# PSUM banks for the row projection widened from two to four, the normalise and sigmoid chains paired, and the last two blocks peeled with an earlier epilogue schedule

A Trainium2 kernel in raw Bass, reviewed for correctness before it was run.

## The reference

~~~python
import numpy as np
import jax
import jax.numpy as jnp
def _softmax(x, axis=-1):
    return jax.nn.softmax(x, axis=axis)
def _gelu(x):
    return jax.nn.gelu(x, approximate=True)
def _silu(x):
    return jax.nn.silu(x)
def _sigmoid(x):
    return jax.nn.sigmoid(x)
def _layernorm(x, axis=-1, eps=1e-5):
    m = jnp.mean(x, axis=axis, keepdims=True)
    v = jnp.var(x, axis=axis, keepdims=True)
    return (x - m) / jnp.sqrt(v + eps)
def _scatter_add(tgt, idx, src, axis=0):
    return tgt.at[idx].add(src)
def _segment_sum(src, seg, n):
    return jax.ops.segment_sum(src, seg, n)
kernel_name = 'mk_adj_preln_d1_adj_256_972561'
def setup_inputs(seed: int = 0):
    np.random.seed(seed)
    _w = jnp.asarray
    def _rec_inputs():
        import jax
        import jax.numpy as jnp
        _gk = jax.random.key(seed)
        x = -0.0005207 + 1.001 * jax.random.normal(jax.random.fold_in(_gk, 1), (8192, 256), jnp.float32)
        _a = jax.random.bernoulli(jax.random.fold_in(_gk, 2), 0.000976562, (8192, 8192))
        adj = _a.astype(jnp.int32)
        return x, adj
    x, adj = _rec_inputs()
    def _L0_gnn_setup():
        import jax, jax.numpy as jnp
        import numpy as np
        MIN_NORM = 1e-15
        EPS = 1e-07
        MASK_FILL = -9000000000000000.0
        def logmap0(x, c):
            K = 1.0 / c
            sqrtK = K ** 0.5
            y = x[:, 1:]
            y_norm = jnp.clip(jnp.linalg.norm(y, axis=-1, keepdims=True), MIN_NORM)
            theta = jnp.clip(x[:, :1] / sqrtK, 1.0 + EPS)
            res = sqrtK * jnp.arccosh(theta) * y / y_norm
            return jnp.concatenate([jnp.zeros_like(x[:, :1]), res], axis=1)
        def proj(x, c):
            K = 1.0 / c
            y = x[:, 1:]
            x0 = jnp.sqrt(K + jnp.sum(y * y, axis=-1, keepdims=True))
            return jnp.concatenate([x0, y], axis=1)
        def expmap0(u, c):
            K = 1.0 / c
            sqrtK = K ** 0.5
            x = u[:, 1:]
            x_norm = jnp.clip(jnp.linalg.norm(x, axis=-1, keepdims=True), MIN_NORM)
            theta = x_norm / sqrtK
            res = jnp.concatenate([sqrtK * jnp.cosh(theta), sqrtK * jnp.sinh(theta) * x / x_norm], axis=1)
            return proj(res, c)
        key = jax.random.key(seed)
        k1, k2, k3, k4, k5 = jax.random.split(key, 5)
        N, D_in, D_out = (8192, 256, 256)
        x = jax.random.normal(k1, (N, D_in), dtype=jnp.float32)
        adj = jax.random.randint(k2, (N, N), 0, 2, dtype=jnp.int32)
        W_gcn = jax.random.normal(k3, (D_in - 1, D_out - 1), dtype=jnp.float32)
        std_w = 1.414 * (2.0 / (D_out + D_out)) ** 0.5
        W_att = jax.random.normal(k4, (D_out, D_out), dtype=jnp.float32) * std_w
        std_a = 1.414 * (2.0 / (2 * D_out + 1)) ** 0.5
        a_att = jax.random.normal(k5, (2 * D_out, 1), dtype=jnp.float32) * std_a
        return {'x': x, 'adj': adj, 'k': 1, 'W_gcn': W_gcn, 'W_att': W_att, 'a_att': a_att}
    _L0_gnn_all = _L0_gnn_setup()
    _L0_gnn_in = {k: v for k, v in _L0_gnn_all.items() if k in ('W_gcn', 'W_att', 'a_att', )}
    del _L0_gnn_all
    return {
        "x": x,
        "adj": adj,
        "L0_gnn_W_gcn": _L0_gnn_in["W_gcn"],
        "L0_gnn_W_att": _L0_gnn_in["W_att"],
        "L0_gnn_a_att": _L0_gnn_in["a_att"],
    }
def reference(x, adj, L0_gnn_W_gcn, L0_gnn_W_att, L0_gnn_a_att):
    import jax
    import jax.numpy as jnp
    def _L0_gnn_ref(x, adj, k, W_gcn, W_att, a_att):
        import jax, jax.numpy as jnp
        import numpy as np
        MIN_NORM = 1e-15
        EPS = 1e-07
        MASK_FILL = -9000000000000000.0
        def logmap0(x, c):
            K = 1.0 / c
            sqrtK = K ** 0.5
            y = x[:, 1:]
            y_norm = jnp.clip(jnp.linalg.norm(y, axis=-1, keepdims=True), MIN_NORM)
            theta = jnp.clip(x[:, :1] / sqrtK, 1.0 + EPS)
            res = sqrtK * jnp.arccosh(theta) * y / y_norm
            return jnp.concatenate([jnp.zeros_like(x[:, :1]), res], axis=1)
        def proj(x, c):
            K = 1.0 / c
            y = x[:, 1:]
            x0 = jnp.sqrt(K + jnp.sum(y * y, axis=-1, keepdims=True))
            return jnp.concatenate([x0, y], axis=1)
        def expmap0(u, c):
            K = 1.0 / c
            sqrtK = K ** 0.5
            x = u[:, 1:]
            x_norm = jnp.clip(jnp.linalg.norm(x, axis=-1, keepdims=True), MIN_NORM)
            theta = x_norm / sqrtK
            res = jnp.concatenate([sqrtK * jnp.cosh(theta), sqrtK * jnp.sinh(theta) * x / x_norm], axis=1)
            return proj(res, c)
        c = float(k)
        N = x.shape[0]
        logx = logmap0(x, c)
        Wx = logx[:, 1:] @ W_gcn
        tmp = jnp.concatenate([jnp.zeros((N, 1), x.dtype), Wx], axis=1)
        fun7 = proj(expmap0(tmp, c), c)
        h_in = logmap0(fun7, c)
        h = h_in @ W_att
        F_ = h.shape[1]
        e = h @ a_att[:F_] + (h @ a_att[F_:]).T
        att = jnp.where(adj > 0, e, MASK_FILL)
        att = jax.nn.softmax(att, axis=1)
        h_prime = att @ h
        emb = jax.nn.elu(h_prime)
        emb = proj(emb, c)
        out = expmap0(jax.nn.sigmoid(logmap0(emb, c)), c)
        return out
    h = jnp.maximum(_layernorm(x, axis=-1), 0.0)
    x = x + _L0_gnn_ref(h, adj, 1, L0_gnn_W_gcn, L0_gnn_W_att, L0_gnn_a_att)
    return x
_drawn_inputs = setup_inputs
def setup_inputs(seed=0):
    import zlib
    import numpy as np
    out = dict(_drawn_inputs(seed))
    spreads = {}
    factors = {}
    for name, (base, spread) in spreads.items():
        noise = np.random.default_rng([zlib.crc32(name.encode()), seed]).standard_normal(out[name].shape)
        drawn = base * np.exp(spread * noise) if base else spread * noise
        out[name] = jnp.asarray(drawn.astype(out[name].dtype))
    for name, factor in factors.items():
        out[name] = (out[name] * factor).astype(out[name].dtype)
    return out
~~~

## The kernel before

This version passed the check below.

Parts that the change does not touch are left out, as marked.

~~~python
import math
from contextlib import ExitStack
import concourse.bass as bass
from concourse import mybir
ALU = mybir.AluOpType
ACT = mybir.ActivationFunctionType
AX = mybir.AxisListType
F32 = mybir.dt.float32
BF16 = mybir.dt.bfloat16
F16 = mybir.dt.float16
U32 = mybir.dt.uint32
I32 = mybir.dt.int32
P = 128
QUAD = 4
B32 = P // QUAD
LN_EPS = 1e-5
NORM_FLOOR2 = 1e-30
THETA_MIN = 1.0 + 2.0 ** -23
ACOSH_MIN = math.acosh(THETA_MIN)
EXP_MASK = 0x7F800000
BETA = 2.0 ** -14
WIDE_T = 64.0
WIDE_NORM = 1024.0
MASK_FILL = -2.0 ** 53
SQRT_MAGIC = float(0x1FBD1DF5)
def after(eng, sem, value):
    if not (isinstance(value, int) and value <= 0):
        eng.wait_ge(sem, value)
class Chain:
    def __init__(self, eng, sem, base):
        self.eng, self.sem, self.base, self.n = eng, sem, base, 0
    def __call__(self, ins):
        ins.then_inc(self.sem, 1)
        self.n += 1
        self.settle()
    def go(self, ins):
        ins.then_inc(self.sem, 1)
        self.n += 1
    def settle(self):
        self.eng.wait_ge(self.sem, self.base + self.n)
def gnn_kernel(nc, x, adj, w_gcn, w_att, a_att, out):
    N, D = x.shape
    DH = D // P
    NQ = N // QUAD
    TILES = N // P
    PAIRS = TILES // 2
    CHUNKS = 8
    CT = TILES // CHUNKS
    CP = CT // 2
    IB = 512
    BLOCKS = N // IB
    G32 = IB // B32
    QTR = 4
    QN = NQ // QTR
    UNITS = 2 * QTR
    UT = TILES // UNITS
    UM = UT // 2
    SLOTS = 2 * UT
    RT = IB // P
    with ExitStack() as ctx:
        def sb(name, shape, dt):
            return ctx.enter_context(nc.sbuf_tensor(name, shape, dt))
        def pb(name, shape, dt=F32):
            return ctx.enter_context(nc.psum_tensor(name, shape, dt))
        def sem(name):
            return ctx.enter_context(nc.semaphore(name))
        xz = sb("xz", [P, TILES * D], F32)
        xz_t = xz[:, :].rearrange("p (t d) -> p t d", d=D)
        LOADF = G32 * QN // 2
        NRAW = 2
# ... lines 71 to 93 left out
        diag = sb("diag", [P, DH, P], F32)
        hmean = sb("hmean", [P, D], F32)
        junk_v = sb("junk_v", [P, 2, D], F32)
        junk_a = sb("junk_a", [P, D], F32)
        st = sb("st", [P, CT, 6], F32)
        c16 = sb("c16", [P, 8, CT], F32)
        s64 = sb("s64", [P, 16, TILES], F32)
        (rstd, nbias, q0, ny2, n2, c_, n_, a_, r_, w_, beta, gs, gr, tv, tmp64, tmp65) = [s64[:, i, :] for i in range(16)]
        sc = sb("sc", [P, 16], F32)
        e8 = sb("e8", [P, 16, 8], F32)
        h32 = gbuf[:, :].bitcast(F32).rearrange("p (t d) -> p t d", d=D)
        wide = ms[:, :, :].bitcast(F32)
        fill, logit, best, top_row = [wide[:, 2 * i:2 * i + 2, :].rearrange("p a b -> p (a b)") for i in range(4)]
        weight = [wide[:, 2 * i:2 * i + 2, :].rearrange("p a b -> p (a b)") for i in (4, 5)]
        diag_top = wide[:, 12:14, :].rearrange("p a b -> p (a b)")
        acc = [[pb(f"acc{b}{h}", [P, IB]) for h in range(DH)] for b in range(2)]
        hp = [pb(f"hp{i}", [P, 512]) for i in range(2)]
        pm = pb("pm", [P, 512])
        pm2 = pb("pm2", [P, 512])
        hTp = [acc[0][i] for i in range(2)]
        zp = [acc[1][i] for i in range(2)]
        consts_set = sem("consts_set")
        ident_cleared = sem("ident_cleared")
        weights_loaded = sem("weights_loaded")
        x_loaded = [sem(f"x_loaded{c}") for c in range(CHUNKS)]
        prep_ready = sem("prep_ready")
        prep_multiplied = sem("prep_multiplied")
        var_ready = sem("var_ready")
# ... lines 122 to 164 left out
        projected = sem("projected")
        hp_read = sem("hp_read")
        neg_ready = sem("neg_ready")
        exp_ready = sem("exp_ready")
        elu_ready = sem("elu_ready")
# ... lines 170 to 175 left out
        cosh_ready = sem("cosh_ready")
        rows_ready = sem("rows_ready")
        xt_loaded = [sem(f"xt_loaded{i}") for i in range(2)]
        stored = [sem(f"stored{i}") for i in range(2)]
        x_nodes = x.rearrange("(a m w e) d -> a w m (e d)", a=QUAD, w=B32, e=2)
        x_rows = x.rearrange("(b k p) d -> b p k d", k=RT, p=P)
        out_rows = out.rearrange("(b k p) d -> b p k d", k=RT, p=P)
        adj_v = adj.rearrange("(b g i) (a n) -> b a i g n", g=G32, i=B32, a=QUAD)
        VCH = 10
        N_NORM, N_ROOT, N_SCALE, N_SIG, N_FIN = 16, 12, 2, 2 * 4 + 11, 4
        block = ctx.enter_context(nc.Block())
        @block.sync
        def _(sp):
            def load_x(c):
                for a in range(QUAD):
                    dst = xz_t[a * B32:(a + 1) * B32, bass.ts(c, CT), :]
                    sp.dma_start(dst.rearrange("p (m e) d -> p m (e d)", e=2),
                                 x_nodes[a, :, bass.ts(c, CP), :]).then_inc(x_loaded[c], 16)
            load_x(0)
            sp.wait_ge(consts_set, 4)
            sp.dma_start(wg[1:P, 0, 0:D - 1], w_gcn[0:P - 1, :]).then_inc(weights_loaded, 16)
            sp.dma_start(wg[:, 1, 0:D - 1], w_gcn[P - 1:D - 1, :]).then_inc(weights_loaded, 16)
            sp.dma_start(wa[:, 0, 0:D], w_att[1:P + 1, :]).then_inc(weights_loaded, 16)
            sp.dma_start(wa[0:P - 1, 1, 0:D], w_att[P + 1:D, :]).then_inc(weights_loaded, 16)
            sp.dma_start(a2b[:, :], a_att[D:2 * D, :].rearrange("d o -> o d").to_broadcast([P, D])).then_inc(weights_loaded, 16)
            for c in range(1, CHUNKS):
# ... lines 202 to 209 left out
            with sp.If(is_wide == 0):
# ... lines 211 to 220 left out
                for b in range(2):
                    sp.wait_ge(stored[b], 16 * (BLOCKS // 2))
            with sp.Else():
                sp.wait_ge(wide_free, 1)
# ... lines 225 to 229 left out
                store_rows(BLOCKS - 1, 0)
                sp.wait_ge(stored[0], 16 * BLOCKS)
        @block.gpsimd
        def _(pool):
# ... lines 234 to 245 left out
            for q in range(NRAW):
                pool.wait_ge(adj_loaded[q], 16 * QUAD)
                pool.tensor_scalar(raw[q], raw[q], 0.0, None, ALU.is_gt).then_inc(is_set, 1)
            pool.wait_ge(flag_ready, 1)
            is_wide = pool.value_load(wide_flag[0:1, 0:1])
# ... lines 251 to 264 left out
        def _(act):
# ... lines 266 to 275 left out
            def h_square(n, k):
                act.wait_ge(h_ready, 2 * n + 2)
                for t in (2 * n, 2 * n + 1):
                    after(act, a_step, t)
                    act.activation(junk_a[:, 0:D - 1], hb[k % 2][:, t % 2, 1:D], ACT.Square,
                                   accum_out=ny2[:, t:t + 1]).then_inc(a_step, 1)
            def hT_copy(n, k):
                act.wait_ge(h_transposed, n + 1)
                after(act, z_multiplied, n - 1)
                act.activation(hT[k % 2], hTp[k % 2][:, :].rearrange("p (h e j) -> p h e j", h=DH, e=2),
                               ACT.Copy).then_inc(hT_copied, 1)
            def node_chunk(c, last=False):
                for k in range(CP):
                    n = c * CP + k
# ... lines 290 to 296 left out
                    if k == 2 and last:
                        act.wait_ge(node_v, 1)
                        act.activation(tmp64, tmp64, ACT.Sqrt).then_inc(node_a, 1)
                    hT_copy(n, k)
# ... lines 301 to 303 left out
            for c in range(CHUNKS):
                node_chunk(c, last=(c == CHUNKS - 1))
            act.wait_ge(node_v, 2)
            act.activation(c_, c_, ACT.Ln).then_inc(node_a, 1)
            act.wait_ge(node_v, 3)
            act.activation(ny2, ny2, ACT.Sqrt).then_inc(node_a, 1)
            act.wait_ge(node_v, 4)
            act.activation(n_, n2, ACT.Sqrt).then_inc(node_a, 1)
            act.wait_ge(node_v, 7)
            act.activation(w_, tv, ACT.Exp, bias=sc[:, 4:5]).then_inc(node_a, 1)
            def scale_unit(ib, u):
# ... lines 315 to 319 left out
                for j in range(UT):
                    src = mv[:, j // 2, :, :].rearrange("p g (i e) -> p (g i) e", e=2)[:, :, j % 2]
                    act.activation(ms[:, (u % 2) * UT + j, :], src, ACT.Copy,
                                   scale=beta[:, u * UT + j:u * UT + j + 1]).then_inc(scaled, 1)
            def exp_rows(j, b):
                for k in range(RT):
                    act.wait_ge(neg_ready, j * RT + (k + 1))
                    act.activation(erow[b][:, k, :], erow[b][:, k, :], ACT.Exp).then_inc(exp_ready, 1)
            def square_rows(j, b, serial=False):
                for k in range(RT):
                    act.wait_ge(elu_ready, j * RT + (k + 1))
                    if not (serial and k == 0):
                        after(act, elu_squared, j * RT + k)
                    act.activation(junk_a[:, 0:D - 1], hrow[:, k, 1:D], ACT.Square,
                                   accum_out=e8[:, 0, k:k + 1]).then_inc(elu_squared, 1)
            def ln_rows(j, b):
                act.wait_ge(ln_arg, j + 1)
                act.activation(e8[:, 5, 0:RT], e8[:, 5, 0:RT], ACT.Ln).then_inc(ln_ready, 1)
            def tanh_rows(j, b):
                act.wait_ge(scale_ready, j + 1)
                for k in range(RT):
                    act.activation(erow[b][:, k, :], hrow[:, k, :], ACT.Tanh,
                                   scale=e8[:, 6, k:k + 1]).then_inc(tanh_ready, 1)
            def cosh_rows(j, b):
                act.wait_ge(norm_ready, j + 1)
                act.activation(e8[:, 10, 0:RT], e8[:, 8, 0:RT], ACT.Exp).then_inc(cosh_ready, 1)
            early = {5: exp_rows, 7: square_rows}
            late = {2: ln_rows, 3: tanh_rows, 5: cosh_rows}
            def main(ib, b, prev, prev2):
                for u in range(UNITS):
                    scale_unit(ib, u)
                    if prev2 and u in late:
                        late[u](ib - 2, b)
                    if prev and u in early:
                        early[u](ib - 1, 1 - b)
            act.wait_ge(flag_ready, 1)
            is_wide = act.value_load(wide_flag[0:1, 0:1])
            with act.If(is_wide == 0):
                act.wait_ge(beta_ready, 1)
                main(0, 0, False, False)
                main(1, 1, True, False)
                with act.Fori(0, BLOCKS // 2 - 1) as k:
                    for b in range(2):
                        main(2 * k + 2 + b, b, True, True)
                for j, fs in ((BLOCKS - 2, late), (BLOCKS - 1, early), (BLOCKS - 1, late)):
                    for f in fs.values():
                        f(j, j % 2)
            with act.Else():
                with act.Fori(0, BLOCKS) as j:
                    for t in range(TILES):
                        act.wait_ge(logit_ready, j * TILES + (t + 1))
                        act.activation(weight[t % 2], weight[t % 2], ACT.Exp).then_inc(weight_ready, 1)
                    exp_rows(j, 0)
                    square_rows(j, 0, serial=True)
                    ln_rows(j, 0)
                    tanh_rows(j, 0)
                    cosh_rows(j, 0)
        @block.tensor
        def _(pe):
            pe.wait_ge(consts_set, 4)
            pe.wait_ge(prep_ready, 1)
            for h in range(DH):
                pe.matmul(pm[:, h * P:(h + 1) * P], ones[:, :], diag[:, h, :], start=True, stop=True)\
                  .then_inc(prep_multiplied, 1)
            def turn(n, k):
# ... lines 385 to 391 left out
            def mult(n, k):
# ... lines 393 to 398 left out
                i.then_inc(z_multiplied, 1)
            def node_chunk(c, last=False):
                for k in range(CP):
                    if not (last and k == CP - 1):
# ... lines 403 to 406 left out
            for c in range(CHUNKS):
                node_chunk(c, last=(c == CHUNKS - 1))
            pe.wait_ge(node_v, 5)
            pe.transpose(pm2[0:3, 0:P], sc[:, 0:3], ident[:, :]).then_inc(node_p, 1)
            pe.wait_ge(node_v, 6)
            pe.matmul(pm2[:, P:P + 3], ones[0:3, :], sc[0:3, 5:8], start=True, stop=True).then_inc(node_p, 1)
            def multiply(ib, b, u, first):
                for j in range(UT):
# ... lines 415 to 423 left out
                    if first:
                        if t == 0:
                            pe.wait_ge(cf_ready, 1)
                        for h in range(DH):
                            for part in range(2):
                                i = pe.matmul((pm, pm2)[h][:, 0:3], g[:, t, part, h * P:(h + 1) * P], cf[:, t, :],
                                              start=(t == 0 and part == 0), stop=(t == TILES - 1 and part == 1))
                        i.then_inc(node_sum, 1)
            def project(j, ks, serial=False):
                pe.wait_ge(acc_copied, (j + 1) * DH)
                for k in ks:
                    if not (k < 2 and (serial or isinstance(j, int) and j == 0)):
                        pe.wait_ge(hp_read, j * RT + (k - 1))
                    for h in range(DH):
                        i = pe.matmul(hp[k % 2][:, 0:D + 1], uT[:, h, k * P:(k + 1) * P], wa[:, h, :],
                                      start=(h == 0), stop=(h == DH - 1))
                    i.then_inc(projected, 1)
            def main(ib, b, prev):
                for u in range(UNITS):
                    if u == 0 and not (isinstance(ib, int) and ib < 2):
                        pe.wait_ge(acc_copied, (ib - 1) * DH)
                    multiply(ib, b, u, isinstance(ib, int) and ib == 0)
                    if prev and u == 1:
                        if isinstance(ib, int) and ib == 1:
                            pe.wait_ge(node_v, 8)
                            for h in range(DH):
                                i = pe.matmul(pm[:, D:2 * D], diag[:, h, :], wa[:, h, 0:D],
                                              start=(h == 0), stop=(h == DH - 1))
                            i.then_inc(node_p, 1)
                        project(ib - 1, (0, 1))
                    if prev and u == 4:
                        project(ib - 1, (2, 3))
            pe.wait_ge(flag_ready, 1)
            is_wide = pe.value_load(wide_flag[0:1, 0:1])
            with pe.If(is_wide == 0):
                main(0, 0, False)
                main(1, 1, True)
                with pe.Fori(0, BLOCKS // 2 - 1) as k:
                    for b in range(2):
                        main(2 * k + 2 + b, b, True)
                project(BLOCKS - 1, range(RT))
            with pe.Else():
                with pe.Fori(0, BLOCKS) as j:
                    pe.wait_ge(best_ready, j + 1)
                    for k in range(RT):
                        i = pe.transpose(hp[0][:, k * P:(k + 1) * P], best[:, k * P:(k + 1) * P], ident[:, :])
                    i.then_inc(best_turned, 1)
                    pe.wait_ge(top_ready, j + 1)
                    pe.matmul(hp[1][:, :], ones[:, :], diag_top, start=True, stop=True).then_inc(top_spread, 1)
                    for t in range(TILES):
                        pe.wait_ge(weight_ready, j * TILES + (t + 1))
# ... lines 475 to 477 left out
                        i.then_inc(multiplied, 1)
                    project(j, range(RT), serial=True)
        @block.vector
        def _(dve):
            step = Chain(dve, v_step, 0)
            dve.memset(wg[:, :, :], 0.0).then_inc(consts_set, 1)
            step(dve.memset(wa[:, :, :], 0.0))
            dve.wait_ge(consts_set, 3)
            dve.tensor_copy(wa[:, 1, D:D + 1], ident[:, P - 1:P]).then_inc(consts_set, 1)
            def fold_weights():
                dve.wait_ge(weights_loaded, 16 * 5)
# ... lines 489 to 492 left out
                dve.tensor_scalar(diag[:, 0, :], ident[:, :], sc[:, 8:9], None, ALU.mult)
                dve.tensor_scalar(diag[:, 1, :], ident[:, :], sc[:, 9:10], None, ALU.mult).then_inc(prep_ready, 1)
                dve.wait_ge(prep_multiplied, DH)
                step(dve.tensor_copy(ub[:, :], pm[:, 0:D]))
# ... lines 497 to 518 left out
            def variance_eps():
                own.settle()
                dve.tensor_scalar(ve, v, LN_EPS, None, ALU.add).then_inc(var_ready, 1)
            def scale(c):
                dve.wait_ge(sd_ready, c + 1)
# ... lines 524 to 535 left out
            def time_clip(c):
                cols = slice(c * CT, (c + 1) * CT)
                own.settle()
                dve.tensor_scalar(q0[:, cols], q0[:, cols], THETA_MIN, None, ALU.max).then_inc(q_ready, 1)
            def z_copy(n, k):
                dve.wait_ge(z_multiplied, n + 1)
                dve.tensor_scalar(xz_t[:, 2 * n:2 * n + 2, :], zp[k % 2][:, :].rearrange("p (t d) -> p t d", d=D),
                                  1.0, None, ALU.mult).then_inc(z_copied, 1)
            def z_square(t):
                dve.wait_ge(z_copied, t // 2 + 1)
                after(dve, z_squared, t - 1)
                dve.scalar_tensor_tensor(out=junk_v[:, t % 2, 0:D - 1], in0=xz_t[:, t, 0:D - 1], scalar=1.0,
                                         in1=xz_t[:, t, 0:D - 1], op0=ALU.mult, op1=ALU.mult,
                                         accum_out=n2[:, t:t + 1]).then_inc(z_squared, 1)
            def q_square(part):
                if part == 0:
                    step.go(dve.tensor_scalar(tmp65, q0, 1.0, None, ALU.subtract))
                else:
                    step.settle()
                    dve.scalar_tensor_tensor(out=tmp64, in0=q0, scalar=1.0, in1=tmp65, op0=ALU.add, op1=ALU.mult)\
                       .then_inc(node_v, 1)
            def q_sum():
                dve.wait_ge(node_a, 1)
                dve.tensor_tensor(c_, q0, tmp64, ALU.add).then_inc(node_v, 1)
            def y_floor():
                dve.wait_ge(a_step, TILES)
                dve.tensor_scalar(ny2, ny2, NORM_FLOOR2, None, ALU.max).then_inc(node_v, 1)
            def turn_unit(ib, u):
                n = ib * UNITS + u
                q = u // 2
                if u % 2 == 0:
                    if not (isinstance(ib, int) and ib == 0 and q < NRAW):
                        dve.wait_ge(adj_loaded[q], (ib + 1) * (16 * QUAD))
                        dve.tensor_scalar(raw[q], raw[q], 0.0, None, ALU.is_gt).then_inc(is_set, 1)
                    dve.wait_ge(is_set, ib * QTR + (q + 1))
                if not (isinstance(ib, int) and ib == 0 and u < 2):
# ... lines 572 to 635 left out
            dve.wait_ge(z_squared, TILES)
            dve.tensor_scalar(n2, n2, NORM_FLOOR2, None, ALU.max).then_inc(node_v, 1)
            dve.wait_ge(node_a, 3)
            step(dve.reciprocal(tmp65, ny2))
# ... lines 640 to 651 left out
            step.settle()
            dve.tensor_scalar(sc[:, 1:2], sc[:, 1:2], -1.0, None, ALU.mult).then_inc(node_v, 1)
            dve.wait_ge(node_p, 1)
            step(dve.tensor_reduce(sc[0:3, 3:4], pm2[0:3, 0:P], AX.X, ALU.max))
            dve.tensor_scalar(sc[0:3, 5:8], ident[0:3, 0:3], sc[0:3, 3:4], None, ALU.mult).then_inc(node_v, 1)
            dve.wait_ge(node_p, 2)
            dve.tensor_scalar(sc[:, 4:5], pm2[:, P:P + 1], -1.0, None, ALU.mult).then_inc(node_v, 1)
            step(dve.reciprocal(xz_t[:, :, D - 1], r_))
            step(dve.tensor_reduce(sc[:, 12:13], pm2[:, P:P + 2], AX.X, ALU.add))
            step(dve.scalar_tensor_tensor(out=sc[:, 12:13], in0=pm2[:, P + 2:P + 3], scalar=WIDE_T / WIDE_NORM,
                                          in1=sc[:, 12:13], op0=ALU.mult, op1=ALU.max))
            dve.tensor_scalar(wide_flag[:, :], sc[:, 12:13], WIDE_T, None, ALU.is_gt).then_inc(flag_ready, 1)
            def split_tiles(ts):
                for t in ts:
# ... lines 666 to 671 left out
            def root(own, dst, arg, half):
                dve.tensor_scalar(dst.bitcast(I32), arg.bitcast(I32), 0.5, SQRT_MAGIC, ALU.mult, ALU.add)
                own(dve.tensor_scalar(half, arg, 0.5, None, ALU.mult))
                rec = e8[:, 15, 0:dst.shape[1]]
                for _ in range(3):
                    own(dve.reciprocal(rec, dst))
                    own(dve.tensor_tensor(rec, rec, half, ALU.mult))
                    own(dve.scalar_tensor_tensor(out=dst, in0=dst, scalar=0.5, in1=rec, op0=ALU.mult, op1=ALU.add))
            def copy_acc(j, b, serial=False):
                dve.wait_ge(multiplied, (j + 1) * TILES)
                if not serial:
                    after(dve, projected, j * RT)
                for h in range(DH):
                    dve.tensor_copy(uT[:, h, :], acc[b][h][:, :]).then_inc(acc_copied, 1)
            def normalise(j, b, ks, serial=False):
                own = Chain(dve, v_norm, j * N_NORM + 4 * ks[0])
                for k in ks:
                    dve.wait_ge(projected, j * RT + (k + 1))
                    if not serial:
                        after(dve, tanh_ready, j * RT)
                    empty, den, rden = [e8[:, i, k:k + 1] for i in (1, 2, 3)]
                    own(dve.tensor_scalar(empty, hp[k % 2][:, D:D + 1], 0.0, None, ALU.is_equal))
                    own(dve.tensor_tensor(den, hp[k % 2][:, D:D + 1], empty, ALU.add))
                    own(dve.reciprocal(rden, den))
                    dve.scalar_tensor_tensor(out=hrow[:, k, :], in0=hmean[:, :], scalar=empty,
                                             in1=hp[k % 2][:, 0:D], op0=ALU.mult, op1=ALU.add).then_inc(hp_read, 1)
                    dve.wait_ge(hp_read, j * RT + (k + 1))
                    dve.tensor_scalar(erow[b][:, k, :], hrow[:, k, :], rden, 0.0, ALU.mult, ALU.min)\
                       .then_inc(neg_ready, 1)
                    own(dve.tensor_scalar(hrow[:, k, :], hrow[:, k, :], rden, 0.0, ALU.mult, ALU.max))
                assert own.n == 4 * len(ks)
            def elu(j, b):
                for k in range(RT):
                    dve.wait_ge(exp_ready, j * RT + (k + 1))
                    dve.scalar_tensor_tensor(out=hrow[:, k, :], in0=erow[b][:, k, :], scalar=-1.0, in1=hrow[:, k, :],
                                             op0=ALU.add, op1=ALU.add).then_inc(elu_ready, 1)
            def elu_norm(j):
                own = Chain(dve, v_root, j * N_ROOT)
                dve.wait_ge(elu_squared, (j + 1) * RT)
                own(dve.tensor_scalar(e8[:, 4, 0:RT], e8[:, 0, 0:RT], NORM_FLOOR2, None, ALU.max))
                own(dve.tensor_scalar(e8[:, 4, RT:2 * RT], e8[:, 0, 0:RT], 1.0, None, ALU.add))
                root(own, e8[:, 7, :], e8[:, 4, :], e8[:, 11, :])
                dve.tensor_tensor(e8[:, 5, 0:RT], e8[:, 7, 0:RT], e8[:, 7, RT:2 * RT], ALU.add).then_inc(ln_arg, 1)
                assert own.n == N_ROOT
            def tanh_scale(j):
                own = Chain(dve, v_scale, j * N_SCALE)
                own(dve.reciprocal(e8[:, 11, 0:RT], e8[:, 7, 0:RT]))
                own(dve.tensor_scalar(e8[:, 11, 0:RT], e8[:, 11, 0:RT], 0.5, None, ALU.mult))
                dve.wait_ge(ln_ready, j + 1)
                dve.scalar_tensor_tensor(out=e8[:, 6, 0:RT], in0=e8[:, 5, 0:RT], scalar=ACOSH_MIN,
                                         in1=e8[:, 11, 0:RT], op0=ALU.max, op1=ALU.mult).then_inc(scale_ready, 1)
                assert own.n == N_SCALE
            def sigmoid(j, b):
                own = Chain(dve, v_sig, j * N_SIG)
                for k in range(RT):
                    dve.wait_ge(tanh_ready, j * RT + (k + 1))
                    own(dve.tensor_scalar(erow[b][:, k, :], erow[b][:, k, :], 0.5, 0.5, ALU.mult, ALU.add))
                    own(dve.scalar_tensor_tensor(out=junk_v[:, k % 2, 0:D - 1], in0=erow[b][:, k, 1:D], scalar=1.0,
                                                 in1=erow[b][:, k, 1:D], op0=ALU.mult, op1=ALU.mult,
                                                 accum_out=e8[:, 9, k:k + 1]))
                own(dve.tensor_scalar(e8[:, 9, 0:RT], e8[:, 9, 0:RT], NORM_FLOOR2, None, ALU.max))
                root(own, e8[:, 8, 0:RT], e8[:, 9, 0:RT], e8[:, 14, 0:RT])
                dve.reciprocal(e8[:, 14, 0:RT], e8[:, 8, 0:RT]).then_inc(norm_ready, 1)
                assert own.n == N_SIG
            def finish(j, pair, b):
                own = Chain(dve, v_fin, j * N_FIN)
                dve.wait_ge(norm_ready, j + 1)
                dve.wait_ge(cosh_ready, j + 1)
                dve.wait_ge(xt_loaded[b], (pair + 1) * 16)
                ex, inv, sh, ch, rn = [e8[:, i, 0:RT] for i in (10, 11, 12, 13, 14)]
                own(dve.reciprocal(inv, ex))
                own(dve.tensor_tensor(sh, ex, inv, ALU.subtract))
                own(dve.tensor_tensor(ch, ex, inv, ALU.add))
                own(dve.scalar_tensor_tensor(out=sh, in0=sh, scalar=0.5, in1=rn, op0=ALU.mult, op1=ALU.mult))
                for k in range(RT):
                    dve.scalar_tensor_tensor(out=xt[b][:, k, 1:D], in0=erow[b][:, k, 1:D], scalar=sh[:, k:k + 1],
                                             in1=xt[b][:, k, 1:D], op0=ALU.mult, op1=ALU.add)
                dve.scalar_tensor_tensor(out=xt[b][:, :, 0], in0=ch, scalar=0.5, in1=xt[b][:, :, 0],
                                         op0=ALU.mult, op1=ALU.add).then_inc(rows_ready, 1)
                assert own.n == N_FIN
            def mean_row():
                dve.wait_ge(node_sum, TILES)
                step(dve.tensor_reduce(sc[:, 10:11], pm[:, 0:3], AX.X, ALU.add))
                step(dve.tensor_reduce(sc[:, 11:12], pm2[:, 0:3], AX.X, ALU.add))
                dve.tensor_scalar(diag[:, 0, :], ones[:, :], sc[:, 10:11], 1.0 / N, ALU.mult, ALU.mult)
                dve.tensor_scalar(diag[:, 1, :], ones[:, :], sc[:, 11:12], 1.0 / N, ALU.mult, ALU.mult)\
                   .then_inc(node_v, 1)
            def main(ib, pair, b, prev, prev2):
                for u in range(UNITS):
                    turn_unit(ib, u)
                    if isinstance(ib, int) and ib == 1 and u == 3:
                        mean_row()
                    if isinstance(ib, int) and ib == 1 and u == 4:
                        dve.wait_ge(node_p, 3)
                        step(dve.tensor_copy(hmean[:, :], pm[:, D:2 * D]))
                    if prev2 and u == 1:
                        elu_norm(ib - 2)
                    if prev and u == 3:
                        copy_acc(ib - 1, 1 - b)
                    if prev2 and u == 3:
                        tanh_scale(ib - 2)
                    if prev and u == 4:
                        normalise(ib - 1, 1 - b, (0, 1))
                    if prev2 and u == 5:
                        sigmoid(ib - 2, b)
                    if prev and u == 6:
                        normalise(ib - 1, 1 - b, (2, 3))
                    if prev and u == 7:
                        elu(ib - 1, 1 - b)
                    if prev2 and u == 7:
                        finish(ib - 2, pair - 1, b)
            dve.wait_ge(flag_ready, 1)
            is_wide = dve.value_load(wide_flag[0:1, 0:1])
            with dve.If(is_wide == 0):
                dve.wait_ge(node_a, 5)
                step(dve.scalar_tensor_tensor(out=tmp64, in0=a_, scalar=1.0, in1=w_, op0=ALU.max, op1=ALU.mult))
                step(dve.tensor_scalar(tmp64.bitcast(I32), tmp64.bitcast(I32), EXP_MASK, None, ALU.bitwise_and))
                dve.tensor_scalar(beta, tmp64, BETA, None, ALU.mult).then_inc(beta_ready, 1)
                dve.wait_ge(beta_ready, 1)
                step(dve.reciprocal(tmp65, beta))
                step(dve.tensor_tensor(gs, w_, tmp65, ALU.mult))
                dve.tensor_tensor(gr, gs, r_, ALU.mult).then_inc(w_ready, 1)
                dve.wait_ge(w_ready, 1)
                N_WIDE = QTR + 1 + 2 * UNITS + 2 * 2 * TILES + (TILES - 1) + 2
                def wide_block(j):
                    own = Chain(dve, v_wide, j * N_WIDE)
                    def turn_wide(u):
                        src = raw[u // 2].bitcast(U32).rearrange("p (g h m w) -> p h m g w", h=2, m=UM, w=B32)
# ... lines 800 to 807 left out
                    for q in range(QTR):
                        dve.wait_ge(adj_loaded[q], (j + (2 if q < NRAW else 1)) * (16 * QUAD))
                        own(dve.tensor_scalar(raw[q], raw[q], 0.0, None, ALU.is_gt))
                    own(dve.memset(best, -3.0e38))
                    for u in range(UNITS):
                        turn_wide(u)
                        for i in range(UT):
                            logits(u, i)
                            ins = dve.tensor_tensor(best, best, logit, ALU.max)
                            if u * UT + i < TILES - 1:
                                own(ins)
                    ins.then_inc(best_ready, 1)
                    dve.wait_ge(best_turned, j + 1)
                    own(dve.tensor_reduce(sc[:, 12:16], hp[0][:, :].rearrange("p (k n) -> p k n", k=RT), AX.X, ALU.max))
                    for k in range(RT):
                        ins = dve.tensor_scalar(diag_top[:, k * P:(k + 1) * P], ident[:, :], sc[:, 12 + k:13 + k], None, ALU.mult)
                    ins.then_inc(top_ready, 1)
                    dve.wait_ge(top_spread, j + 1)
                    own(dve.tensor_copy(top_row, hp[1][:, :]))
# ... lines 827 to 838 left out
                    elu(j, 0)
                    elu_norm(j)
                    tanh_scale(j)
                    sigmoid(j, 0)
                    finish(j, j, 0)
                def column_reciprocals():
                    step(dve.reciprocal(tmp65, gs))
                    step(dve.tensor_copy(cf[:, :, 0], tmp65))
                    step(dve.tensor_tensor(tmp65, tmp65, cf[:, :, 0], ALU.subtract))
                    step(dve.tensor_copy(cf[:, :, 1], tmp65))
                    dve.tensor_tensor(cf[:, :, 2], tmp65, cf[:, :, 1], ALU.subtract).then_inc(cf_ready, 1)
                for u in range(UNITS):
                    split_tiles(range(u * UT, u * UT + UM))
                    if u == 0:
                        column_reciprocals()
                    split_tiles(range(u * UT + UM, (u + 1) * UT))
                    if u >= 2:
                        turn_unit(0, u)
                dve.wait_ge(split, TILES)
                main(1, 0, 1, True, False)
                with dve.Fori(0, BLOCKS // 2 - 1) as k:
                    for b in range(2):
                        main(2 * k + 2 + b, k + 1, b, True, True)
                j = BLOCKS - 2
                elu_norm(j)
                tanh_scale(j)
                sigmoid(j, 0)
                finish(j, j // 2, 0)
                j = BLOCKS - 1
                copy_acc(j, 1)
                normalise(j, 1, (0, 1))
                normalise(j, 1, (2, 3))
                elu(j, 1)
                elu_norm(j)
                tanh_scale(j)
                sigmoid(j, 1)
                finish(j, j // 2, 1)
            with dve.Else():
                dve.wait_ge(is_set, NRAW)
                dve.wait_ge(transposed, 2)
                dve.memset(hmean[:, :], 0.0).then_inc(v_wide_set, 1)
                for t in range(TILES):
                    dve.tensor_scalar(h32[:, t, :], xz_t[:, t, :], r_[:, t:t + 1], None, ALU.mult)\
                       .then_inc(v_wide_set, 1)
                dve.wait_ge(v_wide_set, TILES + 1)
                dve.sem_inc(wide_free, 1)
                with dve.Fori(0, BLOCKS) as j:
                    wide_block(j)
_INS = ["x", "adj", "L0_gnn_W_gcn", "L0_gnn_W_att", "L0_gnn_a_att"]
def kernel(**inputs):
    import numpy as _np
    import concourse.bacc as _bacc
    from concourse import mybir as _mybir
# ... lines 892 to 894 left out
    for name in _INS:
        a = _np.ascontiguousarray(inputs[name])
        arrays[f"in_{name}"] = a
        args.append(nc.dram_tensor(f"in_{name}", a.shape, _mybir.dt.from_np(a.dtype), kind="ExternalInput").ap())
    args.append(nc.dram_tensor("out_rows", inputs["x"].shape, _mybir.dt.float32, kind="ExternalOutput").ap())
# ... lines 900 to 903 left out
~~~

## The change

The change gives each of the four 128-row projections of a block its own PSUM bank, reusing the two preparation banks, so that TensorE no longer waits for VectorE to drain a bank within the block. With four banks, `normalise` works on two row tiles at a time and `sigmoid` issues independent work before waiting, so fewer VectorE round trips are exposed. The last two blocks leave the dynamic loop. In the final one the epilogue of block 14 runs ahead, shortening the serial tail after the last multiply.

~~~diff
--- before.py
+++ after.py
@@ -35,10 +35,10 @@
         self.settle()
     def go(self, ins):
         ins.then_inc(self.sem, 1)
         self.n += 1
-    def settle(self):
-        self.eng.wait_ge(self.sem, self.base + self.n)
+    def settle(self, but=0):
+        self.eng.wait_ge(self.sem, self.base + self.n - but)
 def gnn_kernel(nc, x, adj, w_gcn, w_att, a_att, out):
     N, D = x.shape
     DH = D // P
     NQ = N // QUAD
@@ -106,11 +106,10 @@
         fill, logit, best, top_row = [wide[:, 2 * i:2 * i + 2, :].rearrange("p a b -> p (a b)") for i in range(4)]
         weight = [wide[:, 2 * i:2 * i + 2, :].rearrange("p a b -> p (a b)") for i in (4, 5)]
         diag_top = wide[:, 12:14, :].rearrange("p a b -> p (a b)")
         acc = [[pb(f"acc{b}{h}", [P, IB]) for h in range(DH)] for b in range(2)]
-        hp = [pb(f"hp{i}", [P, 512]) for i in range(2)]
-        pm = pb("pm", [P, 512])
-        pm2 = pb("pm2", [P, 512])
+        hp = [pb(f"hp{i}", [P, 512]) for i in range(RT)]
+        pm, pm2 = hp[3], hp[2]
         hTp = [acc[0][i] for i in range(2)]
         zp = [acc[1][i] for i in range(2)]
         consts_set = sem("consts_set")
         ident_cleared = sem("ident_cleared")
@@ -181,9 +180,9 @@
         x_rows = x.rearrange("(b k p) d -> b p k d", k=RT, p=P)
         out_rows = out.rearrange("(b k p) d -> b p k d", k=RT, p=P)
         adj_v = adj.rearrange("(b g i) (a n) -> b a i g n", g=G32, i=B32, a=QUAD)
         VCH = 10
-        N_NORM, N_ROOT, N_SCALE, N_SIG, N_FIN = 16, 12, 2, 2 * 4 + 11, 4
+        N_NORM, N_ROOT, N_SCALE, N_SIG, N_FIN = 12, 12, 2, 2 * 4 + 11, 4
         block = ctx.enter_context(nc.Block())
         @block.sync
         def _(sp):
             def load_x(c):
@@ -344,27 +343,30 @@
                 act.wait_ge(norm_ready, j + 1)
                 act.activation(e8[:, 10, 0:RT], e8[:, 8, 0:RT], ACT.Exp).then_inc(cosh_ready, 1)
             early = {5: exp_rows, 7: square_rows}
             late = {2: ln_rows, 3: tanh_rows, 5: cosh_rows}
-            def main(ib, b, prev, prev2):
+            early_last = {4: exp_rows, 5: square_rows, 6: ln_rows, 7: tanh_rows}
+            def main(ib, b, prev, prev2, last=False):
                 for u in range(UNITS):
                     scale_unit(ib, u)
                     if prev2 and u in late:
                         late[u](ib - 2, b)
-                    if prev and u in early:
-                        early[u](ib - 1, 1 - b)
+                    if prev and u in (early_last if last else early):
+                        (early_last if last else early)[u](ib - 1, 1 - b)
             act.wait_ge(flag_ready, 1)
             is_wide = act.value_load(wide_flag[0:1, 0:1])
             with act.If(is_wide == 0):
                 act.wait_ge(beta_ready, 1)
                 main(0, 0, False, False)
                 main(1, 1, True, False)
-                with act.Fori(0, BLOCKS // 2 - 1) as k:
+                with act.Fori(0, BLOCKS // 2 - 2) as k:
                     for b in range(2):
                         main(2 * k + 2 + b, b, True, True)
-                for j, fs in ((BLOCKS - 2, late), (BLOCKS - 1, early), (BLOCKS - 1, late)):
-                    for f in fs.values():
-                        f(j, j % 2)
+                main(BLOCKS - 2, 0, True, True)
+                main(BLOCKS - 1, 1, True, True, last=True)
+                cosh_rows(BLOCKS - 2, 0)
+                for f in (*early.values(), *late.values()):
+                    f(BLOCKS - 1, 1)
             with act.Else():
                 with act.Fori(0, BLOCKS) as j:
                     for t in range(TILES):
                         act.wait_ge(logit_ready, j * TILES + (t + 1))
@@ -431,15 +433,18 @@
                         i.then_inc(node_sum, 1)
             def project(j, ks, serial=False):
                 pe.wait_ge(acc_copied, (j + 1) * DH)
                 for k in ks:
-                    if not (k < 2 and (serial or isinstance(j, int) and j == 0)):
-                        pe.wait_ge(hp_read, j * RT + (k - 1))
+                    if isinstance(j, int) and j == 0:
+                        if k == 3:
+                            pe.wait_ge(node_v, 9)
+                    elif not serial:
+                        pe.wait_ge(hp_read, (j - 1) * RT + (k + 1))
                     for h in range(DH):
-                        i = pe.matmul(hp[k % 2][:, 0:D + 1], uT[:, h, k * P:(k + 1) * P], wa[:, h, :],
+                        i = pe.matmul(hp[k][:, 0:D + 1], uT[:, h, k * P:(k + 1) * P], wa[:, h, :],
                                       start=(h == 0), stop=(h == DH - 1))
                     i.then_inc(projected, 1)
-            def main(ib, b, prev):
+            def main(ib, b, prev, last=False):
                 for u in range(UNITS):
                     if u == 0 and not (isinstance(ib, int) and ib < 2):
                         pe.wait_ge(acc_copied, (ib - 1) * DH)
                     multiply(ib, b, u, isinstance(ib, int) and ib == 0)
@@ -449,19 +454,21 @@
                             for h in range(DH):
                                 i = pe.matmul(pm[:, D:2 * D], diag[:, h, :], wa[:, h, 0:D],
                                               start=(h == 0), stop=(h == DH - 1))
                             i.then_inc(node_p, 1)
-                        project(ib - 1, (0, 1))
-                    if prev and u == 4:
+                        project(ib - 1, range(RT) if last else (0, 1))
+                    if prev and u == 4 and not last:
                         project(ib - 1, (2, 3))
             pe.wait_ge(flag_ready, 1)
             is_wide = pe.value_load(wide_flag[0:1, 0:1])
             with pe.If(is_wide == 0):
                 main(0, 0, False)
                 main(1, 1, True)
-                with pe.Fori(0, BLOCKS // 2 - 1) as k:
+                with pe.Fori(0, BLOCKS // 2 - 2) as k:
                     for b in range(2):
                         main(2 * k + 2 + b, b, True)
+                main(BLOCKS - 2, 0, True)
+                main(BLOCKS - 1, 1, True, last=True)
                 project(BLOCKS - 1, range(RT))
             with pe.Else():
                 with pe.Fori(0, BLOCKS) as j:
                     pe.wait_ge(best_ready, j + 1)
@@ -683,24 +690,33 @@
                     after(dve, projected, j * RT)
                 for h in range(DH):
                     dve.tensor_copy(uT[:, h, :], acc[b][h][:, :]).then_inc(acc_copied, 1)
             def normalise(j, b, ks, serial=False):
-                own = Chain(dve, v_norm, j * N_NORM + 4 * ks[0])
-                for k in ks:
-                    dve.wait_ge(projected, j * RT + (k + 1))
+                for pair in range(ks[0], ks[-1], 2):
+                    own = Chain(dve, v_norm, j * N_NORM + N_NORM // 4 * pair)
+                    two = (pair, pair + 1)
+                    empty, den, rden = [e8[:, i, pair:pair + 2] for i in (1, 2, 3)]
+                    for i, k in enumerate(two):
+                        dve.wait_ge(projected, j * RT + (k + 1))
+                        own.go(dve.tensor_scalar(empty[:, i:i + 1], hp[k][:, D:D + 1], 0.0, None, ALU.is_equal))
+                    for i, k in enumerate(two):
+                        own.settle()
+                        ins = dve.tensor_tensor(den[:, i:i + 1], hp[k][:, D:D + 1], empty[:, i:i + 1], ALU.add)
+                    own(ins)
+                    own(dve.reciprocal(rden, den))
                     if not serial:
                         after(dve, tanh_ready, j * RT)
-                    empty, den, rden = [e8[:, i, k:k + 1] for i in (1, 2, 3)]
-                    own(dve.tensor_scalar(empty, hp[k % 2][:, D:D + 1], 0.0, None, ALU.is_equal))
-                    own(dve.tensor_tensor(den, hp[k % 2][:, D:D + 1], empty, ALU.add))
-                    own(dve.reciprocal(rden, den))
-                    dve.scalar_tensor_tensor(out=hrow[:, k, :], in0=hmean[:, :], scalar=empty,
-                                             in1=hp[k % 2][:, 0:D], op0=ALU.mult, op1=ALU.add).then_inc(hp_read, 1)
-                    dve.wait_ge(hp_read, j * RT + (k + 1))
-                    dve.tensor_scalar(erow[b][:, k, :], hrow[:, k, :], rden, 0.0, ALU.mult, ALU.min)\
-                       .then_inc(neg_ready, 1)
-                    own(dve.tensor_scalar(hrow[:, k, :], hrow[:, k, :], rden, 0.0, ALU.mult, ALU.max))
-                assert own.n == 4 * len(ks)
+                    for i, k in enumerate(two):
+                        dve.scalar_tensor_tensor(out=hrow[:, k, :], in0=hmean[:, :], scalar=empty[:, i:i + 1],
+                                                 in1=hp[k][:, 0:D], op0=ALU.mult, op1=ALU.add).then_inc(hp_read, 1)
+                    for i, k in enumerate(two):
+                        dve.wait_ge(hp_read, j * RT + (k + 1))
+                        dve.tensor_scalar(erow[b][:, k, :], hrow[:, k, :], rden[:, i:i + 1], 0.0, ALU.mult, ALU.min)\
+                           .then_inc(neg_ready, 1)
+                        own.go(dve.tensor_scalar(hrow[:, k, :], hrow[:, k, :], rden[:, i:i + 1], 0.0,
+                                                 ALU.mult, ALU.max))
+                    own.settle()
+                    assert own.n == N_NORM // 2
             def elu(j, b):
                 for k in range(RT):
                     dve.wait_ge(exp_ready, j * RT + (k + 1))
                     dve.scalar_tensor_tensor(out=hrow[:, k, :], in0=erow[b][:, k, :], scalar=-1.0, in1=hrow[:, k, :],
@@ -724,12 +740,15 @@
             def sigmoid(j, b):
                 own = Chain(dve, v_sig, j * N_SIG)
                 for k in range(RT):
                     dve.wait_ge(tanh_ready, j * RT + (k + 1))
-                    own(dve.tensor_scalar(erow[b][:, k, :], erow[b][:, k, :], 0.5, 0.5, ALU.mult, ALU.add))
-                    own(dve.scalar_tensor_tensor(out=junk_v[:, k % 2, 0:D - 1], in0=erow[b][:, k, 1:D], scalar=1.0,
-                                                 in1=erow[b][:, k, 1:D], op0=ALU.mult, op1=ALU.mult,
-                                                 accum_out=e8[:, 9, k:k + 1]))
+                    own.go(dve.tensor_scalar(erow[b][:, k, :], erow[b][:, k, :], 0.5, 0.5, ALU.mult, ALU.add))
+                for k in range(RT):
+                    own.settle(1 if k >= 2 else 0)
+                    own.go(dve.scalar_tensor_tensor(out=junk_v[:, k % 2, 0:D - 1], in0=erow[b][:, k, 1:D], scalar=1.0,
+                                                    in1=erow[b][:, k, 1:D], op0=ALU.mult, op1=ALU.mult,
+                                                    accum_out=e8[:, 9, k:k + 1]))
+                own.settle()
                 own(dve.tensor_scalar(e8[:, 9, 0:RT], e8[:, 9, 0:RT], NORM_FLOOR2, None, ALU.max))
                 root(own, e8[:, 8, 0:RT], e8[:, 9, 0:RT], e8[:, 14, 0:RT])
                 dve.reciprocal(e8[:, 14, 0:RT], e8[:, 8, 0:RT]).then_inc(norm_ready, 1)
                 assert own.n == N_SIG
@@ -755,32 +774,37 @@
                 step(dve.tensor_reduce(sc[:, 11:12], pm2[:, 0:3], AX.X, ALU.add))
                 dve.tensor_scalar(diag[:, 0, :], ones[:, :], sc[:, 10:11], 1.0 / N, ALU.mult, ALU.mult)
                 dve.tensor_scalar(diag[:, 1, :], ones[:, :], sc[:, 11:12], 1.0 / N, ALU.mult, ALU.mult)\
                    .then_inc(node_v, 1)
-            def main(ib, pair, b, prev, prev2):
+            def main(ib, pair, b, prev, prev2, last=False):
                 for u in range(UNITS):
                     turn_unit(ib, u)
                     if isinstance(ib, int) and ib == 1 and u == 3:
                         mean_row()
                     if isinstance(ib, int) and ib == 1 and u == 4:
                         dve.wait_ge(node_p, 3)
-                        step(dve.tensor_copy(hmean[:, :], pm[:, D:2 * D]))
+                        dve.tensor_copy(hmean[:, :], pm[:, D:2 * D]).then_inc(node_v, 1)
+                        dve.wait_ge(node_v, 9)
                     if prev2 and u == 1:
                         elu_norm(ib - 2)
                     if prev and u == 3:
                         copy_acc(ib - 1, 1 - b)
                     if prev2 and u == 3:
                         tanh_scale(ib - 2)
                     if prev and u == 4:
-                        normalise(ib - 1, 1 - b, (0, 1))
+                        normalise(ib - 1, 1 - b, range(RT) if last else (0, 1))
                     if prev2 and u == 5:
                         sigmoid(ib - 2, b)
-                    if prev and u == 6:
+                    if prev and u == (5 if last else 7):
+                        elu(ib - 1, 1 - b)
+                    if prev and u == 6 and not last:
                         normalise(ib - 1, 1 - b, (2, 3))
-                    if prev and u == 7:
-                        elu(ib - 1, 1 - b)
-                    if prev2 and u == 7:
+                    if prev2 and u == (6 if last else 7):
                         finish(ib - 2, pair - 1, b)
+                    if last and u == 6:
+                        elu_norm(ib - 1)
+                    if last and u == 7:
+                        tanh_scale(ib - 1)
             dve.wait_ge(flag_ready, 1)
             is_wide = dve.value_load(wide_flag[0:1, 0:1])
             with dve.If(is_wide == 0):
                 dve.wait_ge(node_a, 5)
@@ -855,20 +879,19 @@
                     if u >= 2:
                         turn_unit(0, u)
                 dve.wait_ge(split, TILES)
                 main(1, 0, 1, True, False)
-                with dve.Fori(0, BLOCKS // 2 - 1) as k:
+                with dve.Fori(0, BLOCKS // 2 - 2) as k:
                     for b in range(2):
                         main(2 * k + 2 + b, k + 1, b, True, True)
+                main(BLOCKS - 2, BLOCKS // 2 - 1, 0, True, True)
+                main(BLOCKS - 1, BLOCKS // 2 - 1, 1, True, True, last=True)
                 j = BLOCKS - 2
-                elu_norm(j)
-                tanh_scale(j)
                 sigmoid(j, 0)
                 finish(j, j // 2, 0)
                 j = BLOCKS - 1
                 copy_acc(j, 1)
-                normalise(j, 1, (0, 1))
-                normalise(j, 1, (2, 3))
+                normalise(j, 1, range(RT))
                 elu(j, 1)
                 elu_norm(j)
                 tanh_scale(j)
                 sigmoid(j, 1)
~~~

## The check

The check is the build for the chip, then a run in the instruction-level simulator with its race detector on. The run must end, and the outputs must be finite and agree with the reference within bounds. The ways it can end:

A. it passes
B. a data race: two accesses to the same memory (SBUF, PSUM or DRAM) that nothing orders, a PSUM bank conflict among them
C. a semaphore race: a wait that different increments can meet, or an increment or clear that is not ordered with a wait and can change what the wait sees
D. deadlock or hang: instructions wait on each other for ever, whether the build finds the cycle, the simulator stops, or the run times out
E. NaN or inf turns up in an output or on the way
F. wrong values: finite, but they differ from the reference by more than the check allows
G. a read of memory that was never written or still holds another tile's data, or an access out of bounds
H. the build refuses the kernel: no space, an operand or instruction that the hardware rules do not allow, or a check of the builder such as low-precision accumulation
I. the chip stops the program with an error

## The review, before the run

**PSUM aliasing (`pm, pm2 = hp[3], hp[2]`).** The bank count stays 4 + 4 = 8. The preparation uses of `pm` and `pm2` are read before `flag_ready`. In block 0 both hold the node sums, and no `project` runs then.
- In block 1 TensorE waits `node_v` 8 at u=1. `mean_row` posts it after both reduces have settled, so `hp[2]` is free for k=2 at u=4.
- `hp[3]` also holds the mean product in columns D to 2D. VectorE copies that to `hmean` and posts `node_v`, and k=3 waits `pe.wait_ge(node_v, 9)`.
- The visible increments are seven before the flag, `mean_row` is the eighth (the old PE wait for 8 agrees), and the copy is the ninth. VectorE copies at u=4 before it needs `projected` 3 at u=6, so there is no cycle.

**Bank reuse across blocks.** `project(j)` waits `hp_read >= (j-1)*RT + (k+1)`. Each block posts four in the order 0 to 3, so this is the last read of `hp[k]` for block j-1. The `empty` and `den` reads come earlier and are settled. In the wide branch no wait remains, but `best_ready` for trip j follows VectorE's `normalise` of trip j-1. `acc_copied` then orders the transpose and top-row readers of `hp[0]` and `hp[1]`.

**`normalise` counts.** Each pair posts 2 (`empty`) + 1 (second `den`) + 1 (reciprocal) + 2 (max) = 6 = `N_NORM // 2`. Bases are 12j and 12j+6. `range(0,1,2)`, `range(2,3,2)` and `range(0,3,2)` give the right pairs. The first `den` carries no increment, but the second one's in-order completion covers it, as `root` already relies on. Moving the `tanh_ready` wait down is safe, because `hrow` is first written after it. The final `own.settle()` covers the in-place `hrow` writes before `elu`.

**`sigmoid` counts.** Four scales, four squares, one max and ten in `root` make 19 = `N_SIG`. The k=0 square waits for 4, so all scales have landed. k=2 waits for 5, so `junk_v[0]` is free. k=3 waits for 6, so `junk_v[1]` is free.

**Peeled blocks.** The loop covers ib 2 to 13 in six trips, then 14 and 15. All three engines agree. `pair` is ib//2, so `finish` receives (12,6,0), (13,6,1), (14,7,0) and (15,7,1). The visible `isinstance(ib, int)` tests also compare the value, so integer 14 and 15 are not mistaken for first blocks. The hidden lines in `turn_unit`, `scale_unit` and `multiply` already handle integer 1.

**Deadlock in block 15.**
- TensorE at u=1 waits `acc_copied` 30 from VectorE u=3. Units 0 and 1 are already multiplied, so the two `ms` halves can be refilled.
- VectorE u=4 needs four projections from PE u=1 and `tanh_ready` 56 from ScalarE u=3.
- ScalarE u=4 waits for that `normalise`. VectorE u=5 runs `sigmoid(13)` and then `elu(14)`, which ScalarE's u=4 `exp_rows` feeds.
- ScalarE u=5 runs `cosh_rows(13)` and `square_rows(14)`. VectorE u=6 uses both in `finish(13)` and `elu_norm(14)`.
- ScalarE u=6 ln, VectorE u=7 scale and ScalarE u=7 tanh follow in order. `scale_unit` precedes each such wait, so VectorE's next `turn_unit` is not blocked.

**Shared `e8` columns.** Column 11 passes from `finish(13)`, settled, to `elu_norm(14)`. Column 6 is rewritten after `tanh_ready` 56 was observed. Column 0 is rewritten by ScalarE only after `elu_ready` of block 14, later than `elu_norm(13)`. Column 10 is rewritten after `norm_ready` 15, which follows `finish(13)`. `erow[0]` was last read by `finish(12)` in block 14.

**Numerics, shapes and space.** The arithmetic is the same, the slices have matching widths, and no SBUF is added.

**Least trusted.** The reordered block-15 epilogue, because the sync engine's `xt` load order is not visible. `finish(13)` at u=6 still follows the block's last adjacency quarter.

A 89%, B 3%, C 1%, D 3%, E 0.5%, F 1.5%, G 0.5%, H 1%, I 0.5%

Forecast: A.

## The result

The version passed the check.

## Which parts matter

Each of these was run through the same check:

- the change without its part at lines 39 to 112 (from `def settle(self):`) of the kernel before: was refused by the build ("IndexError: list index out of range /   line 380, in gnn_kernel: @block.tensor /   line 466, in _: main(1, 1, True)")
- the change without its part at lines 461 to 702 (from `with pe.Fori(0, BLOCKS // 2 - 1) as k:`) of the kernel before: failed with a data race ("RaceCondition: Single-core race (core 0) / READ(e8) without proper synchronization with prior op WRITE(e8) which is DVE instruction #505, but this READ is only synchronized with DVE instructions through #503. / Prior Instruction I-5627 : DVE TensorScalarPtr wait:S[tanh_ready]>=R[DVE_tmp_5522] out=[dt.float32@e8_set+8:[[128, 128], [1, 1]]] in=[dt.float32@hp0_set+256:[[512, 128], [1, 1]], 0] op0=AluOpType.is_equal reverse0=False op1=AluOpType.bypass reverse1=False apply_transpose=False is_tensor_scalar_addr=False is_scalar_tensor_tensor=False is_tensor_ten")

## Why

The pass rests on three things: semaphore counts rescaled with the code, banks handed over by explicit waits, and one order of the last two blocks on all engines.

**Chain bases.** The new `normalise` posts six increments per pair: two `empty`, one on the second `den`, one `reciprocal`, two max operations. That is twelve per block, and the base `j * N_NORM + N_NORM // 4 * pair` with `N_NORM = 12` gives 12j and 12j+6.

The run without lines 461 to 702 shows the slip. The old body posts four per row, sixteen per block, while the base advances by only twelve. The assert `own.n == 4 * len(ks)` still holds, so the build does not object. Block 0 is right (bases 0 and 8). At j = 1 sixteen increments already stand, so the wait for 13 passes at once and `den` may read `empty` before it lands. The report fits: the unprotected write is the `is_equal` operation, its output `e8_set+8` is row 1, column 0 of `e8`, and its input is column 256 of `hp0`. That run also put back the old TensorE loop and the `k % 2` banks of `normalise`, but the race came first.

**Four banks.** Without lines 39 to 112 the build stopped with `IndexError` under `main(1, 1, True)`: `hp[k]` reaches k = 2 while the list holds two tensors. That shows the widened list is needed, not that the alias is safe.

**The alias `pm, pm2 = hp[3], hp[2]`.** By reading, two waits make it safe.
- In block 1 TensorE waits `node_v` 8 before the mean product. `mean_row` posts it after settling both reduces, so `hp[2]` is free.
- The mean product fills columns 256 to 511 of `hp[3]`, and projection k = 3 writes columns 0 to 256, so they share column 256 and the bank. The `hmean` copy now posts the ninth `node_v`, and `pe.wait_ge(node_v, 9)` stands before that projection. Dropping this wait would let TensorE write the bank while VectorE reads it (not run).

From block 1 on, `hp_read >= (j - 1) * RT + (k + 1)` is exactly the previous block's last read of `hp[k]`.

**Sigmoid.** The k = 0 square waits for all four scales. At k = 2 the wait is for five, which includes the square that last used `junk_v[0]`; at k = 3 it is for six, covering `junk_v[1]`. The block total is 4 + 4 + 1 + 10 = 19 = `N_SIG`.

**Peeled blocks.** `BLOCKS` is 16, so six loop trips cover ib 2 to 13, then 14 and 15. In block 15 no supply listed here depends on the wait it feeds:
- TensorE multiplies units 0 and 1, then waits for `acc_copied` 30 from VectorE's u = 3.
- VectorE's u = 4 then needs those projections and `tanh_ready` 56, which ScalarE posts at u = 3.
- Exp at ScalarE u = 4 feeds `elu(14)` at VectorE u = 5; the squares at u = 5 feed `elu_norm(14)` at u = 6; ln at u = 6 feeds `tanh_scale(14)` at u = 7, and tanh follows.

`tanh_scale(14)` rewrites row 6 of `e8` (the review's column 6) after `tanh_ready` 56 has been seen. `finish(13)` has settled its reads of row 11 before `elu_norm(14)` writes it.

**Not settled.** The two runs test the count and the list length only. The alias waits, the sigmoid waits and the block-15 order rest on the pass and on reading. The reported instruction waits on `tanh_ready`, which the old `normalise` does only when not `serial`. This points to the `is_wide == 0` branch, so the wide branch, whose `project` now has no `hp_read` wait, may not have been run. Its call of `normalise` and the sync engine's load order are left out.

## On a chip

The first `den` of a pair carries no increment, so the `reciprocal` relies on the second `den` completing after it; the Trainium skill's VectorE page says one intervening operation removed such a stale read in its trials, but no chip run of this kernel is shown. The PSUM page says a chip raises an error when two engines touch one bank and quadrant at once, so on a chip the sharing of `hp[2]` and `hp[3]` rests on the semaphore waits in the code.

## The review in hindsight

The forecast of a pass was right. The deciding steps were the recount "2 (`empty`) + 1 (second `den`) + 1 (reciprocal) + 2 (max) = 6 = `N_NORM // 2`" with bases 12j and 12j+6, and the walk from `node_v` 8 to 9 across the aliased banks. The run with the old `normalise` body confirms that the first was the right thing to count: base and increments disagreed there, and the race followed. The walk through block 15, named as the least trusted place, paired each wait that it listed with a supplier that comes earlier or does not depend on it, and the check ended without a hang. No step of the review is contradicted by the result. Its argument for the wide branch, through `best_ready` and `acc_copied`, is consistent with the visible lines, but no run shown is known to have entered that branch.

## What to carry to other kernels

When a semaphore chain is given a base computed from a per-trip constant, recount the increments in the body against that constant and try the second trip. The waits of block 0 can be right even with a wrong constant, as in the run above, and an assert on the local count that does not name the constant does not see it. When a PSUM tensor is made an alias of another, list every old reader and writer of the whole bank, not only of the columns rewritten, and find the wait that stands before the first new write.
